# A change to a kernel

A Trainium2 kernel in raw Bass. Each change is traced through the code before it is run; then its result is given, and at the end why.

## The inputs

The reference program's inputs, by name, type and shape:

~~~text
x: float32 [1250, 512]
src: int32 [20000]
dst: int32 [20000]
edge_attr_4: float32 [20000, 4]
L0_gnn_W: float32 [512, 512]
L0_gnn_W_edge: float32 [4, 512]
L0_gnn_att_src: float32 [4, 128]
L0_gnn_att_dst: float32 [4, 128]
L0_gnn_att_edge: float32 [4, 128]
L0_gnn_bias: float32 [512]
L0_gnn_gamma: float32 [512]
L0_gnn_beta: float32 [512]
L0_mix_Wq: float32 [512, 512]
L0_mix_bq: float32 [512]
L0_mix_Wk: float32 [512, 512]
L0_mix_bk: float32 [512]
L0_mix_Wv: float32 [512, 512]
L0_mix_bv: float32 [512]
L0_mix_Wo: float32 [512, 512]
L0_mix_bo: float32 [512]
L0_ffn_rc_w1: float32 [512, 512, 3]
L0_ffn_rc_b1: float32 [512]
L0_ffn_rc_w2: float32 [10, 512, 3]
L0_ffn_rc_b2: float32 [10]
L0_ffn_sh_w1: float32 [256, 512, 9]
L0_ffn_sh_b1: float32 [256]
L0_ffn_sh_w2: float32 [512, 256, 1]
L0_ffn_sh_b2: float32 [512]
L0_ffn_e_w1: float32 [10, 512, 256]
L0_ffn_e_b1: float32 [10, 256]
L0_ffn_e_w2: float32 [10, 256, 512]
L0_ffn_e_b2: float32 [10, 512]
L0_ffn_ln_g: float32 [512]
L0_ffn_ln_b: float32 [512]
~~~

## The kernel

This version passes the check below. Parts that the changes do not touch are left out, as marked.

~~~python
from contextlib import ExitStack
import concourse.bass as bass
from concourse import mybir
F32 = mybir.dt.float32
F32R = mybir.dt.float32r
I32 = mybir.dt.int32
ALU = mybir.AluOpType
ACT = mybir.ActivationFunctionType
AX = mybir.AxisListType
P = 128
N = 1250
D = 512
KT = D // P
NT = -(-N // P)
NP = NT * P
LAST = N - (NT - 1) * P
SPANS = [(0, 512), (512, 512), (1024, N - 1024)]
FULL_SPANS = [(0, 512), (512, 512), (1024, NP - 1024)]
# ... lines 19 to 26 left out
XE, HID = 10, 256
HT = HID // P
RC_TAPS, SH_TAPS = 3, 9
PAD = SH_TAPS // 2
# ... lines 31 to 33 left out
SS = 4
# ... lines 35 to 39 left out
        self.eng, self.sem, self.done = eng, sem, 0
# ... lines 41 to 44 left out
def rows(t):
    return P if t < NT - 1 else LAST
def layer(nc, a, out):
# ... lines 48 to 55 left out
    with ctx:
        def keep(name, shape, dt=F32):
            return ctx.enter_context(nc.sbuf_tensor(name, shape, dt))
        ident = keep("ident", [P, P])
        ones = keep("ones", [P, P])
        x1 = keep("x1", [P, NT, D])
# ... lines 62 to 65 left out
        def gkeep(name, shape, dt=F32):
            return gat.enter_context(nc.sbuf_tensor(name, shape, dt))
# ... lines 68 to 72 left out
        before = gkeep("before", [P, P])
        mix = ExitStack()
        ctx.enter_context(mix)
        def mkeep(name, shape, dt=F32):
            return mix.enter_context(nc.sbuf_tensor(name, shape, dt))
# ... lines 78 to 80 left out
        with ExitStack() as s:
            def sb(name, shape, dt=F32):
                return s.enter_context(nc.sbuf_tensor(name, shape, dt))
            semaphores = []
            def sem(name):
                semaphores.append(nc.alloc_semaphore(name))
                return semaphores[-1]
# ... lines 88 to 102 left out
            row = sb("row", [P, 2, D + GH])
# ... lines 104 to 143 left out
            with nc.Block() as block:
                @block.sync
                def _(sp):
                    sp.dma_start(x1[:, 0:NT - 1, :], a["x"][0:(NT - 1) * P, :].rearrange("(t p) d -> p t d", p=P)).then_inc(s_x, 16)
                    sp.wait_ge(s_zero, 1)
                    sp.dma_start(x1[0:LAST, NT - 1, :], a["x"][(NT - 1) * P:N, :]).then_inc(s_x, 16)
                    sp.dma_start(w_gat[:], a["gat_w"].rearrange("(k p) o -> p k o", p=P)).then_inc(s_w, 16)
                    sp.dma_start(att[:, 0, :], a["att_src"].rearrange("h c -> (h c)").partition_broadcast(P)).then_inc(s_w, 16)
                    sp.dma_start(att[:, 1, :], a["att_dst"].rearrange("h c -> (h c)").partition_broadcast(P)).then_inc(s_w, 16)
# ... lines 153 to 157 left out
                    sp.dma_start(b_v[:], a["bv"].partition_broadcast(P)).then_inc(s_wq, 16)
# ... lines 159 to 162 left out
                    sp.dma_start(att_edge[:], a["att_edge"].rearrange("h c -> (h c)").partition_broadcast(P)).then_inc(s_in, 16)
# ... lines 164 to 176 left out
                def _(pool):
                    step = Steps(pool, s_p)
                    pool.memset(x1[:, NT - 1, :], 0.0).then_inc(s_zero, 1)
# ... lines 180 to 192 left out
                def _(dve):
# ... lines 194 to 213 left out
                    for t in range(NT):
                        if t >= 2:
                            dve.wait_ge(s_tr, t - 1)
                        dve.tensor_scalar(xn[:, t % 2, :], x1[:, t, :], mv[:, t, 0:1], rstd[:, t:t + 1],
                                          ALU.subtract, ALU.mult).then_inc(s_xn, 1)
# ... lines 219 to 256 left out
                    for m in range(KT):
                        for j, (at, n) in enumerate(FULL_SPANS):
# ... lines 259 to 262 left out
                            dve.tensor_tensor(q_t[:, m, at:at + n], q_t[:, m, at:at + n], ksum[:, i % 2, 0:n],
                                              ALU.mult).then_inc(s_ks_out, 1)
# ... lines 265 to 346 left out
        class Attention:
            def __init__(self, s, phase):
                def sb(name, shape, dt=F32):
                    return s.enter_context(nc.sbuf_tensor(f"{name}_{phase}", shape, dt))
                def psum(name):
                    return s.enter_context(nc.psum_tensor(f"{name}_{phase}", [P, 512], F32))
                def sem(name):
                    return s.enter_context(nc.semaphore(f"{name}_{phase}"))
# ... lines 355 to 391 left out
            def tile_logits(self, pe, made, i):
                t, j = TILES[i]
                at, n = SPANS[j]
# ... lines 395 to 400 left out
            def max_row(self, pe, made, j):
                at, n = FULL_SPANS[j]
# ... lines 403 to 409 left out
            def score(self, pe, h, b, u):
                j, m = UNITS[u]
                at, n = FULL_SPANS[j]
# ... lines 413 to 465 left out
            def finish(self, dve, h, b, j, pair):
                at, n = FULL_SPANS[j]
# ... lines 468 to 471 left out
                dve.tensor_tensor(att_out[b * MD:(b + 1) * MD, bass.ds(pair, 1), at:at + n], self.raw[0:MD, r, 0:n],
                                  self.inv[:, r, 0:n], ALU.mult).then_inc(self.s_att, 1)
# ... lines 474 to 494 left out
            def row(self, act, made, b, j):
                at, n = FULL_SPANS[j]
                act.wait_ge(self.s_row, made * 3 + (j + 1))
                act.copy(q_now[b][MD:MD + 1, at:at + n], self.logits_nm[0:1, 0:n]).then_inc(self.s_rowc, 1)
# ... lines 499 to 502 left out
            def copy_sums(self, act, h, b, j):
                n = FULL_SPANS[j][1]
# ... lines 505 to 507 left out
            def act_unit(self, act, p, b, u):
                h = p * 2 + b
                j, m = UNITS[u]
                n = FULL_SPANS[j][1]
# ... lines 512 to 514 left out
                act.activation(self.prob[0:rows(m), u % 3, 0:n], self.logits_mn[u % 2][0:rows(m), 0:n],
# ... lines 516 to 551 left out
        with ExitStack() as s:
            def sb(name, shape, dt=F32):
                return s.enter_context(nc.sbuf_tensor(name, shape, dt))
            def sem(name):
                return s.enter_context(nc.semaphore(name))
# ... lines 557 to 571 left out
            s_lg = sem("logits_ready")
# ... lines 573 to 576 left out
            with nc.Block() as block:
                @block.sync
                def _(sp):
                    def load(k, c):
                        sp.dma_start(targets[k][:], a["dst_row"][bass.ds(c * P, P)].partition_broadcast(P)).then_inc(s_row[k], 16)
# ... lines 582 to 587 left out
                def _(pool):
                    def copy_index(k, c):
                        pool.tensor_copy(src_now[k][:], idx_i[:, bass.ds(c, 1), 0]).then_inc(s_idx, 1)
                    def gather(k):
                        pool.indirect_dma_start(source_now[k][:], None, source_table,
                                                bass.IndirectOffsetOnAxis(ap=src_now[k][:], axis=0)).then_inc(s_got[k], 16)
                    def store(k):
                        pool.indirect_dma_start(max_table, bass.IndirectOffsetOnAxis(ap=key_now[k][:], axis=0),
# ... lines 596 to 623 left out
                def _(dve):
                    def first_edges(p, i):
# ... lines 626 to 628 left out
                        dve.tensor_scalar(other[k][:], targets[k][:], dst_f[:, bass.ds(c, 1)], NEG, ALU.not_equal, ALU.mult)
                        dve.scalar_tensor_tensor(out=scratch_f[k][:], in0=targets[k][:], scalar=dst_f[:, bass.ds(c, 1)], in1=before[:],
                                                 op0=ALU.is_equal, op1=ALU.mult, accum_out=earlier[k][:]).then_inc(s_first, 1)
                    def logits(p, i):
                        dve.wait_ge(s_got[i % GS], (p * (PAIR // GS) + i // GS) * 16 + 16)
                        dve.tensor_tensor(logit_now[i % SS][:], source_now[i % GS][:], logit[:, bass.ds(p * PAIR + i, 1), :],
                                          ALU.add).then_inc(s_lg, 1)
                    def maxima(p, i):
# ... lines 637 to 641 left out
                        dve.scalar_tensor_tensor(out=key_now[k][:], in0=earlier[k][:], scalar=SKIP,
                                                 in1=key[:, bass.ds(c, 1)], op0=ALU.mult, op1=ALU.add)
                        dve.scalar_tensor_tensor(out=row_idx[:, bass.ds(c, 1)], in0=earlier[k][:], scalar=SKIP,
                                                 in1=dst_f[:, bass.ds(c, 1)], op0=ALU.mult, op1=ALU.add)
# ... lines 646 to 659 left out
                def _(act):
                    def keep_logits(p, i):
                        act.wait_ge(s_lg, p * PAIR + (i + 1))
                        act.copy(logit[:, bass.ds(p * PAIR + i, 1), :], logit_now[i % SS][:]).then_inc(s_lc, 1)
# ... lines 664 to 669 left out
                def _(pe):
                    def spread_logits(p, i):
                        c, k = p * PAIR + i, i % SS
                        pe.wait_ge(s_lg, c + 1)
                        pe.wait_ge(s_mx, p * PAIR + max(i - 1, 0))
                        for h in range(GH):
                            ins = pe.matmul(spread[i % 2][:, h, :], logit_now[k][:, h:h + 1].broadcast_to([P, P]), ident[:],
# ... lines 677 to 683 left out
        with ExitStack() as s:
            def sb(name, shape, dt=F32):
                return s.enter_context(nc.sbuf_tensor(name, shape, dt))
            def sem(name):
                return s.enter_context(nc.semaphore(name))
# ... lines 689 to 699 left out
            with nc.Block() as block:
# ... lines 701 to 720 left out
                def _(dve):
# ... lines 722 to 729 left out
                    dve.scalar_tensor_tensor(out=target[:, :, GH:2 * GH], in0=node_max[:], scalar=SLOPE, in1=node_max[:],
                                             op0=ALU.mult, op1=ALU.max).then_inc(s_tg, 1)
        with ExitStack() as s:
            def sb(name, shape, dt=F32):
                return s.enter_context(nc.sbuf_tensor(name, shape, dt))
            def sem(name):
                return s.enter_context(nc.semaphore(name))
# ... lines 737 to 758 left out
            s_add = [sem(f"sums_{k}_added") for k in range(SS)]
            with nc.Block() as block:
                @block.sync
                def _(sp):
                    def load(k, c):
                        sp.dma_start(targets[k][:], a["dst_row"][bass.ds(c * P, P)].partition_broadcast(P)).then_inc(s_row[k], 16)
# ... lines 765 to 768 left out
                def _(pool):
                    def copy_indices(k, c):
                        pool.tensor_copy(idx_now[k][:], idx_i[:, bass.ds(c, 1), :]).then_inc(s_idx, 1)
                    def gather(k):
                        pool.indirect_dma_start(target_now[k][:], None, target_table,
                                                bass.IndirectOffsetOnAxis(ap=idx_now[k][:, 1:2], axis=0)).then_inc(s_got[k], 16)
                        pool.indirect_dma_start(feat[k][:], None, feature_table,
                                                bass.IndirectOffsetOnAxis(ap=idx_now[k][:, 0:1], axis=0)).then_inc(s_got[k], 16)
                    def add(k):
                        pool.indirect_dma_start(sums_table[k], bass.IndirectOffsetOnAxis(ap=row_now[k][:], axis=0),
                                                summed_sb[k][:], None, bounds_check=NP - 1, oob_is_err=False,
                                                compute_op=ALU.add).then_inc(s_add[k], 16)
# ... lines 781 to 804 left out
                    for k in range(SS):
                        pool.wait_ge(s_add[k], 16 * CH // SS)
                @block.vector
                def _(dve):
                    def exponents(p, i):
                        c, k, g = p * PAIR + i, i % SS, i % GS
                        dve.wait_ge(s_row[k], (p * (PAIR // SS) + i // SS) * 16 + 16)
                        dve.tensor_scalar(same[k][:], targets[k][:], dst_f[:, bass.ds(c, 1)], None, ALU.is_equal).then_inc(s_same, 1)
                        dve.wait_ge(s_got[g], (p * (PAIR // GS) + i // GS) * 32 + (GOT + 32))
                        dve.tensor_tensor(expo[k][:], logit[:, bass.ds(c, 1), :], target_now[g][:, 0:GH], ALU.add).then_inc(s_ch, 1)
                        dve.wait_ge(s_ch, c * 3 + 1)
                        dve.scalar_tensor_tensor(out=expo[k][:], in0=expo[k][:], scalar=SLOPE, in1=expo[k][:],
                                                 op0=ALU.mult, op1=ALU.max).then_inc(s_ch, 1)
                        dve.wait_ge(s_ch, c * 3 + 2)
                        dve.tensor_tensor(expo[k][:], expo[k][:], target_now[g][:, GH:2 * GH], ALU.subtract).then_inc(s_ch, 1)
                    def messages(p, i):
# ... lines 821 to 823 left out
                        dve.tensor_tensor(f, f, weight[i % SS][:].unsqueeze(2).broadcast_to([P, GH, GC]), ALU.mult).then_inc(s_msg, 1)
                    def weight_sums(p, i):
                        c, k = p * PAIR + i, i % SS
                        dve.wait_ge(s_add[k], (p * (PAIR // SS) + i // SS) * 16)
                        dve.tensor_copy(row_now[k][:], row_idx[:, bass.ds(c, 1)])
# ... lines 829 to 840 left out
                def _(act):
                    def copy_sums(p, i):
                        c, k, turn = p * PAIR + i, i % SS, p * (PAIR // SS) + i // SS
                        act.wait_ge(s_add[k], turn * 16)
# ... lines 845 to 870 left out
        with ExitStack() as s:
            def sb(name, shape, dt=F32):
                return s.enter_context(nc.sbuf_tensor(name, shape, dt))
            def sem(name):
                return s.enter_context(nc.semaphore(name))
# ... lines 876 to 882 left out
            with nc.Block() as block:
                @block.sync
                def _(sp):
                    sp.dma_start(w_o[:], a["wo_t"].rearrange("(k p) o -> p k o", p=P)).then_inc(s_w, 16)
                    sp.dma_start(b_o[:], a["bo"].partition_broadcast(P)).then_inc(s_w, 16)
# ... lines 888 to 898 left out
                def _(dve):
                    dve.wait_ge(s_w, 32)
                    for t in range(NT):
                        dve.tensor_tensor(x1[:, t, :], x1[:, t, :], b_o[:], ALU.add).then_inc(s_b, 1)
                    for t in range(NT):
                        dve.wait_ge(s_b, t + 1)
                        dve.wait_ge(s_m, t + 1)
                        dve.tensor_tensor(x1[:, t, :], x1[:, t, :], ps[t % 2][:], ALU.add).then_inc(s_x, 1)
        mix.close()
        gat.close()
        with ExitStack() as s:
            def sb(name, shape, dt=F32):
                return s.enter_context(nc.sbuf_tensor(name, shape, dt))
            def sem(name):
                return s.enter_context(nc.semaphore(name))
# ... lines 914 to 935 left out
            with nc.Block() as block:
                @block.sync
                def _(sp):
                    for t in range(NT):
# ... lines 940 to 944 left out
                        if t == 0:
                            for dst, name in ((bias, "gat_bias"), (gamma, "gamma"), (beta, "beta")):
                                sp.dma_start(dst[:], a[name].partition_broadcast(P)).then_inc(s_c, 16)
                @block.vector
                def _(dve):
                    step = Steps(dve, s_d)
                    dve.memset(eps_bn[:], BN_EPS).then_inc(s_eps, 1)
                    for t in range(NT):
# ... lines 953 to 961 left out
                        step(dve.tensor_tensor(f, f, weight[:, b, :].unsqueeze(2).broadcast_to([P, GH, GC]), ALU.mult))
# ... lines 963 to 968 left out
                    for t in range(NT):
                        dve.scalar_tensor_tensor(out=node[:, t, :], in0=mean_ps[:], scalar=-1.0 / N, in1=node[:, t, :],
                                                 op0=ALU.mult, op1=ALU.add).then_inc(s_node, 1)
                    dve.wait_ge(s_dev, 1)
                    step(dve.reciprocal(scale[:], scale[:]))
                    step(dve.tensor_tensor(scale[:], scale[:], gamma[:], ALU.mult))
                    for t in range(NT):
                        dve.wait_ge(s_sq, t + 1)
                        step(dve.tensor_tensor(node[:, t, :], node[:, t, :], scale[:], ALU.mult))
                        step(dve.tensor_tensor(node[:, t, :], node[:, t, :], beta[:], ALU.add))
                        dve.tensor_tensor(x1[:, t, :], x1[:, t, :], node[:, t, :], ALU.add)
                @block.tensor
                def _(pe):
                    for t in range(NT):
                        pe.wait_ge(s_free, t + 1)
                        ins = pe.matmul(mean_ps[:], ones[0:rows(t), :], node[0:rows(t), t, :], start=(t == 0), stop=(t == NT - 1))
                    ins.then_inc(s_mean, 1)
                    for t in range(NT):
                        pe.wait_ge(s_sq, t + 1)
                        pe.matmul(var_ps[:], ones[0:rows(t), :], square[0:rows(t), t % 2, :], start=(t == 0),
# ... lines 989 to 999 left out
        with ExitStack() as s:
            def sb(name, shape, dt=F32):
                return s.enter_context(nc.sbuf_tensor(name, shape, dt))
            def sem(name):
                return s.enter_context(nc.semaphore(name))
            HALO = NP + 2 * PAD
# ... lines 1006 to 1012 stand in the diff
            w_f32 = [sb(f"w_f32_{b}", [P, 2 * EW]) for b in range(2)]
            w_split = [[sb(f"w_{part}_{b}", [P, 2 * EW], F32R) for part in ("hi", "lo")] for b in range(2)]
            rc_b1 = sb("rc_b1", [P, KT])
            rc_b2 = sb("rc_b2", [P, XE])
            sh_b1 = sb("sh_b1", [P, HT])
# ... lines 1018 to 1033 stand in the diff
            negative = rc_act[:, 1 + HT, 0:1024].rearrange("p (b n) -> p b n", b=2)
            stats = sb("f_stats", [P, 6])
            mv = sb("f_mv", [P, NT, 2])
            std = sb("f_std", [P, NT])
            rstd = sb("f_rstd", [P, NT])
            up = [s.enter_context(nc.psum_tensor(f"up{b}", [P, 512], F32)) for b in range(6)]
            down = [s.enter_context(nc.psum_tensor(f"down{b}", [P, 512], F32)) for b in range(2)]
            s_cw = [sem(f"conv_weights_{b}_loaded") for b in range(2)]
            s_chi = sem("conv_weights_high_ready")
            s_clo = sem("conv_weights_low_ready")
            s_bias = sem("biases_loaded")
            s_exp = [sem(f"expert_{b}_loaded") for b in range(2)]
# ... lines 1046 to 1051 stand in the diff
            s_yn = sem("yn_ready")
            s_tr = sem("yn_transposed")
            s_yh = sem("yn_t_high_ready")
            s_yt = sem("yn_t_low_ready")
            s_part = sem("conv_portion_used")
            s_unit = sem("hidden_unit_ready")
            s_act = sem("hidden_unit_activated")
# ... lines 1059 to 1063 left out
            s_lg = sem("router_logits_ready")
# ... lines 1065 to 1070 left out
            s_dn = sem("token_tile_ready")
            s_add = sem("token_tile_added")
# ... lines 1073 to 1075 left out
            PORTIONS = [("rc_w1", m, 0) for m in range(KT)] + [("sh_w1", m, 3 * r) for m in range(HT) for r in range(3)]
            NPOR = len(PORTIONS)
            CONV = (KT + HT) * 3
            EU = HT * 3
# ... lines 1080 to 1084 left out
            def conv_view(w):
                return w[:, 0:CW].rearrange("p (j k o) -> p j k o", j=RC_TAPS, k=KT)
            def layer_view(w, j):
                return w[:, j * EW:(j + 1) * EW].rearrange("p (k o) -> p k o", k=KT if j == 0 else HT)
            with nc.Block() as block:
                @block.sync
                def _(sp):
                    def portion(n):
                        name, m, tap = PORTIONS[n]
                        sp.dma_start(conv_view(w_f32[n % 2]), a[name][m, tap:tap + RC_TAPS].rearrange("j (k p) o -> p j k o", p=P)).then_inc(s_cw[n % 2], 16)
                    for n in range(2):
                        portion(n)
# ... lines 1097 to 1108 stand in the diff
                        portion(n)
                    def expert(b, e):
                        sp.dma_start(layer_view(w_f32[b], 0), a["e_w1"][bass.ds(e, 1), :, :].rearrange("e (k p) o -> p (e k) o", p=P)).then_inc(s_exp[b], 16)
                        sp.dma_start(layer_view(w_f32[b], 1), a["e_w2"][bass.ds(e, 1), :, :].rearrange("e (k p) o -> p (e k) o", p=P)).then_inc(s_exp[b], 16)
                        sp.dma_start(e_b1[b][:], a["e_b1_cols"][bass.ds(e, 1), :, :].rearrange("e p k -> p (e k)")).then_inc(s_exp[b], 16)
                    for b in range(2):
                        sp.wait_ge(s_clo, NPOR - 1 + b)
                        expert(b, b)
                    with sp.Fori(1, XE // 2) as u:
                        for b in range(2):
                            sp.wait_ge(s_elo[0], u * 2 + (b - 1))
                            sp.wait_ge(s_elo[1], u * 2 + (b - 1))
                            sp.wait_ge(s_h, u * (2 * EU) + (b - 1) * EU)
                            expert(b, u * 2 + b)
                    for t in range(NT):
                        sp.wait_ge(s_out, t + 1)
                        sp.dma_start(out[t * P:t * P + rows(t), :], yn[0:rows(t), t, :]).then_inc(s_st, 16)
# ... lines 1126 to 1131 stand in the diff
                    def split_product(bank, terms, start=True, stop=True):
                        passes = [(w[i], x[j]) for w, x in terms for i, j in ((0, 0), (0, 1), (1, 0))]
                        for n, (w, x) in enumerate(passes):
                            ins = pe.matmul(bank, w, x, start=start and n == 0, stop=stop and n == len(passes) - 1)
                        return ins
                    for t in range(NT):
                        pe.wait_ge(s_yn, t + 1)
                        if t >= 2:
                            pe.wait_ge(s_yt, t - 1)
                        for k in range(KT):
                            ins = pe.transpose(down[t % 2][:, k * P:(k + 1) * P], yn[:, t, k * P:(k + 1) * P], ident[:])
# ... lines 1143 to 1146 left out
                    for n, (name, m, tap) in enumerate(PORTIONS):
# ... lines 1148 to 1153 left out
                        for j, (at, width) in enumerate(SPANS):
# ... lines 1155 to 1157 left out
                            for i in range(RC_TAPS):
                                col = at + PAD - (RC_TAPS if router else SH_TAPS) // 2 + tap + i
                                for k in range(KT):
                                    terms.append(((hi[:, i, k, :], lo[:, i, k, :]),
                                                  (yn_t[0][:, k, col:col + width], yn_t[1][:, k, col:col + width])))
                            ins = split_product(up[3 * (output % 2) + j][:, 0:width], terms, begin, end)
                            if end:
                                ins.then_inc(s_unit, 1)
                            elif j == 2:
# ... lines 1167 to 1181 stand in the diff
                        pe.wait_ge(s_elo[0], e + 1)
                        hi, lo = (layer_view(w, 0) for w in w_split[b])
                        for i in range(EU):
                            m, (at, n) = i // 3, SPANS[i % 3]
                            if isinstance(e, int) and e == 0:
                                pe.wait_ge(s_act, CONV - EU + i + 1)
                            else:
                                pe.wait_ge(s_low, e * EU + (i + 1 - EU))
                            split_product(up[i][:, 0:n], [((hi[:, k, m * P:(m + 1) * P], lo[:, k, m * P:(m + 1) * P]),
                                                           (yn_t[0][:, k, PAD + at:PAD + at + n], yn_t[1][:, k, PAD + at:PAD + at + n]))
                                                          for k in range(KT)]).then_inc(s_unit, 1)
                    def second_layer(b, e):
                        pe.wait_ge(s_ehi[1], e + 1)
                        pe.wait_ge(s_elo[1], e + 1)
                        pe.wait_ge(s_hh, e * EU + EU)
                        pe.wait_ge(s_h, e * EU + EU)
                        hi, lo = (layer_view(w, 1) for w in w_split[b])
                        h_hi, h_lo = h_act[b]
                        for t in range(NT):
                            n = rows(t)
                            pe.wait_ge(s_add, e * NT + (NT + t - 1))
                            split_product(down[t % 2][0:n, :], [((h_hi[:, k, t * P:t * P + n], h_lo[:, k, t * P:t * P + n]),
                                                                 (hi[:, k, :], lo[:, k, :])) for k in range(HT)]).then_inc(s_dn, 1)
                    first_layer(0, 0)
                    pe.wait_ge(s_gate, 1)
                    for q in range(3):
                        if q == 2:
                            pe.wait_ge(s_gtc, 1)
                        for t in range(4 * q, min(4 * q + 4, NT)):
                            ins = pe.transpose(down[q % 2][0:XE + 1, (t % 4) * P:(t % 4 + 1) * P], gates[:, t, :], ident[:])
# ... lines 1212 to 1214 left out
                    for t in range(NT):
                        if t >= 2:
                            pe.wait_ge(s_add, t - 1)
                        n = rows(t)
                        for k in range(HT):
                            pe.matmul(down[t % 2][0:n, :], sh_act[:, k, t * P:t * P + n], sh_w2[:, k, :], start=(k == 0), stop=False)
                        pe.matmul(down[t % 2][0:n, :], gates_t[:, t * P:t * P + n], out_bias[:], start=False, stop=True).then_inc(s_dn, 1)
                    with pe.Fori(0, XE // 2 - 1) as u:
# ... lines 1223 to 1226 left out
                    first_layer(1, XE - 1)
                    second_layer(0, XE - 2)
                    second_layer(1, XE - 1)
                @block.scalar
                def _(act):
# ... lines 1232 to 1242 left out
                    def split_expert(b, e, turn, j):
# ... lines 1244 to 1246 left out
                        elif j == 0:
                            act.wait_ge(s_unit, e * EU + (CONV - EU))
                        else:
                            act.wait_ge(s_dn, e * NT)
                        act.copy(w_split[b][0][:, j * EW:(j + 1) * EW], w_f32[b][:, j * EW:(j + 1) * EW]).then_inc(s_ehi[j], 1)
                    act.wait_ge(s_stat, 1)
                    act.activation(std[:], mv[:, :, 1], ACT.Sqrt, bias=eps_ln[:]).then_inc(s_std, 1)
                    split_conv(0)
                    split_conv(1)
                    act.wait_ge(s_zero, 3)
                    for t in range(NT):
                        n = rows(t)
# ... lines 1259 to 1265 stand in the diff
                        if router or tap == SH_TAPS - 3:
                            for j, (at, width) in enumerate(SPANS):
                                act.wait_ge(s_unit, i + 1)
                                bank = up[3 * ((m if router else KT + m) % 2) + j][:, 0:width]
                                if router:
                                    act.activation(rc_act[:, m, PAD + at:PAD + at + width], bank, ACT.Gelu,
                                                   bias=rc_b1[:, m:m + 1]).then_inc(s_act, 1)
                                else:
                                    act.activation(sh_act[:, m, at:at + width], bank, ACT.Silu,
# ... lines 1275 to 1285 left out
                    def hidden(b, e):
                        for i in range(EU + 2):
                            if i < EU:
                                m, n = i // 3, SPANS[i % 3][1]
                                need(act, s_h, e * EU + (i - 2))
                                act.wait_ge(s_unit, e * EU + (CONV + i + 1))
                                act.activation(hidden_f32[:, i % 3, 0:n], up[i][:, 0:n], ACT.Relu,
                                               bias=e_b1[b][:, m:m + 1]).then_inc(s_act, 1)
                            if 0 <= i - 1 < EU:
                                n = SPANS[(i - 1) % 3][1]
                                act.wait_ge(s_low, e * EU + i)
                                act.activation(negative[:, (i - 1) % 2, 0:n], negative[:, (i - 1) % 2, 0:n], ACT.Exp).then_inc(s_ex, 1)
                            if 0 <= i - 2 < EU:
                                m, (at, n) = (i - 2) // 3, SPANS[(i - 2) % 3]
                                if i == 2 and not (isinstance(e, int) and e < 2):
                                    act.wait_ge(s_dn, e * NT)
                                act.wait_ge(s_elu, e * EU + (i - 1))
                                act.copy(h_act[b][0][:, m, at:at + n], hidden_f32[:, (i - 2) % 3, 0:n]).then_inc(s_hh, 1)
                    hidden(0, 0)
                    split_expert(1, 1, 0, 1)
                    split_expert(0, 2, 1, 0)
                    hidden(1, 1)
                    split_expert(0, 2, 1, 1)
                    split_expert(1, 3, 1, 0)
                    with act.Fori(1, XE // 2 - 1) as u:
                        hidden(0, u * 2)
                        split_expert(1, u * 2 + 1, u, 1)
                        split_expert(0, u * 2 + 2, u + 1, 0)
                        hidden(1, u * 2 + 1)
                        split_expert(0, u * 2 + 2, u + 1, 1)
                        split_expert(1, u * 2 + 3, u + 1, 0)
                    hidden(0, XE - 2)
                    split_expert(1, XE - 1, XE // 2 - 1, 1)
                    hidden(1, XE - 1)
# ... lines 1320 to 1322 left out
                def _(dve):
# ... lines 1324 to 1328 left out
                    def split_expert(b, e, j):
                        cols = slice(j * EW, (j + 1) * EW)
# ... lines 1331 to 1333 left out
                    dve.memset(rc_act[:], 0.0).then_inc(s_zero, 1)
                    for t in range(NT):
                        step(dve.bn_stats(stats[:], x1[:, t, :]))
# ... lines 1337 to 1342 left out
                    for part in range(2):
                        dve.tensor_copy(yn_t[part][:], rc_act[:]).then_inc(s_zero, 1)
# ... lines 1345 to 1347 left out
                    def to_columns(t):
                        n = rows(t)
                        dve.wait_ge(s_yh, t + 1)
                        cols = slice(PAD + t * P, PAD + t * P + n)
                        dve.tensor_tensor(yn_t[1][:, :, cols], down[t % 2][:].rearrange("p (k n) -> p k n", k=KT)[:, :, 0:n],
                                          yn_t[0][:, :, cols], ALU.subtract).then_inc(s_yt, 1)
                    for t in range(NT):
                        dve.tensor_scalar(yn[:, t, :], x1[:, t, :], mv[:, t, 0:1], rstd[:, t:t + 1],
                                          ALU.subtract, ALU.mult).then_inc(s_yn, 1)
                        if t >= 1:
                            to_columns(t - 1)
# ... lines 1359 to 1367 stand in the diff
                        dve.wait_ge(s_lg, t + 1)
                        dve.tensor_tensor(logits[:, t, :], down[t % 2][:, 0:XE], rc_b2[:], ALU.add).then_inc(s_lgc, 1)
                    dve.wait_ge(s_lgc, NT)
                    def spread(v):
                        return v.unsqueeze(2).broadcast_to([P, NT, XE])
                    for r, hot in enumerate((first, second)):
                        step(dve.tensor_reduce(top[:, r, :], logits[:], AX.X, ALU.max))
                        step(dve.tensor_tensor(place, logits[:], spread(top[:, r, :]), ALU.not_equal))
                        step(dve.scalar_tensor_tensor(out=place, in0=place, scalar=float(XE), in1=number,
                                                      op0=ALU.mult, op1=ALU.add))
                        step(dve.tensor_reduce(which[:], place, AX.X, ALU.min))
                        step(dve.tensor_tensor(hot, number, spread(which[:]), ALU.is_equal))
                        if r == 0:
                            step(dve.scalar_tensor_tensor(out=logits[:], in0=hot, scalar=NEG, in1=logits[:],
                                                          op0=ALU.mult, op1=ALU.add))
# ... lines 1383 to 1386 left out
                    step(dve.tensor_tensor(share[:, 1, :], share[:, 1, :], share[:, 0, :], ALU.mult))
                    step(dve.tensor_tensor(first, first, spread(share[:, 0, :]), ALU.mult))
                    step(dve.tensor_tensor(second, second, spread(share[:, 1, :]), ALU.mult))
                    step(dve.memset(gates[:, :, XE:XE + 1], 1.0))
                    dve.tensor_tensor(gates[:, :, 0:XE], first, second, ALU.add).then_inc(s_gate, 1)
                    for n in range(GATES_AT + 2, NPOR):
                        split_conv(n)
# ... lines 1394 to 1400 stand in the diff
                                need(dve, s_elu, e * EU + (i - 1))
# ... lines 1402 to 1407 stand in the diff
                                dve.scalar_tensor_tensor(out=hidden_f32[:, r, 0:n], in0=negative[:, (i - 1) % 2, 0:n], scalar=-1.0,
                                                         in1=hidden_f32[:, r, 0:n], op0=ALU.add, op1=ALU.add).then_inc(s_elu, 1)
                            if 0 <= i - 2 < EU:
                                m, (at, n) = (i - 2) // 3, SPANS[(i - 2) % 3]
# ... lines 1412 to 1425 stand in the diff
                        dve.wait_ge(s_gt, q + 1)
                        dve.tensor_copy(gates_t[:, q * 512:q * 512 + n], down[q % 2][0:XE + 1, 0:n]).then_inc(s_gtc, 1)
                    for t in range(NT):
                        n = rows(t)
                        dve.wait_ge(s_dn, t + 1)
# ... lines 1431 to 1455 stand in the diff
                        ins = dve.bn_aggr(mv[:, t, :], stats[:])
                        if t == NT - 1:
                            ins.then_inc(s_stat, 1)
                        else:
                            step(ins)
                    dve.wait_ge(s_std, 2)
                    step(dve.reciprocal(rstd[:], std[:]))
                    for t in range(NT):
                        step(dve.tensor_scalar(yn[:, t, :], yn[:, t, :], mv[:, t, 0:1], rstd[:, t:t + 1], ALU.subtract, ALU.mult))
                        step(dve.tensor_tensor(yn[:, t, :], yn[:, t, :], ln_g[:], ALU.mult))
                        dve.tensor_tensor(yn[:, t, :], yn[:, t, :], x1[:, t, :], ALU.add).then_inc(s_out, 1)
def lay_out(v):
# ... lines 1468 to 1475 left out
    return {
# ... lines 1477 to 1484 left out
        "rc_w1": c(v["L0_ffn_rc_w1"].reshape(KT, P, D, RC_TAPS).transpose(0, 3, 2, 1)), "rc_b1": v["L0_ffn_rc_b1"],
        "rc_w2": c(v["L0_ffn_rc_w2"].transpose(2, 1, 0)), "rc_b2": v["L0_ffn_rc_b2"],
        "sh_w1": c(v["L0_ffn_sh_w1"].reshape(HT, P, D, SH_TAPS).transpose(0, 3, 2, 1)), "sh_b1": v["L0_ffn_sh_b1"],
        "sh_w2": c(v["L0_ffn_sh_w2"][:, :, 0].T), "sh_b2": v["L0_ffn_sh_b2"],
        "e_w1": v["L0_ffn_e_w1"], "e_b1_cols": c(v["L0_ffn_e_b1"].reshape(XE, HT, P).transpose(0, 2, 1)), "e_w2": v["L0_ffn_e_w2"], "e_b2": v["L0_ffn_e_b2"],
        "ln_g": v["L0_ffn_ln_g"], "ln_b": v["L0_ffn_ln_b"],
# ... lines 1491 to 1498 left out
    ins = {name: nc.dram_tensor(f"in_{name}", v.shape, mybir.dt.from_np(v.dtype), kind="ExternalInput").ap()
           for name, v in laid.items()}
# ... lines 1501 to 1504 left out
~~~

## The check

Each version is built for the chip and then run in the instruction-level simulator with its race detector on. The run must end, and the outputs must be finite and agree with the reference within bounds. A version can fail by a data race, a semaphore race, a deadlock, NaN or inf, wrong values, a read of memory that it has not written, or a refusal by the build. The simulator fills memory that was never written with NaN and refuses most reads of bytes that still belong to an earlier tile. The race detector takes semaphore waits and drains, with what follows from them, as order. Queue order serves between TensorE's matmuls and transposes, except in the row-tile case below; on another engine it does not order a compute instruction's write after an earlier compute instruction's read, whatever the distance. It also counts as data races, when nothing orders them, two engines on one PSUM bank and 32-partition quadrant, reads included; two matmuls from different row tiles of one tiling mode into one bank and quadrant; and two Pool instructions in which different Q7 cores both read or both write the same 16 partitions, the cores being counted from each operand's start partition. A wait on an engine's compute instruction covers its earlier compute instructions. Most reads of SBUF or PSUM bytes last written under another tensor's name are refused, padding included.

## Change 1, to the kernel above

~~~diff
--- before.py
+++ after.py
@@ -1006,7 +1006,7 @@
             yn = sb("yn", [P, NT, D])
             yn_t = [sb(f"yn_t_{part}", [P, KT, HALO], F32R) for part in ("hi", "lo")]
             rc_act = sb("rc_act", [P, KT, HALO])
-            rc_w2 = sb("rc_w2", [P, RC_TAPS, KT, XE])
+            rc_w2 = sb("rc_w2", [P, KT, RC_TAPS * 32])
             sh_w2 = sb("sh_w2", [P, HT, D])
             CW = RC_TAPS * KT * P
             EW = KT * HID
@@ -1018,16 +1018,17 @@
             e_b1 = [sb(f"e_b1_{b}", [P, HT]) for b in range(2)]
             out_bias = sb("out_bias", [XE + 1, D])
             ln_g = sb("ln_g", [P, D])
-            ln_b = sb("ln_b", [P, D])
             h_act = [[sb(f"h_{part}_{b}", [P, HT, N], F32R) for part in ("hi", "lo")] for b in range(2)]
             hidden_f32 = sb("hidden_f32", [P, 3, 512])
             logits = sb("logits", [P, NT, XE])
-            first, second, place, number = (hidden_f32[:, i // 2, i % 2 * 256:i % 2 * 256 + NT * XE]
-                                            .rearrange("p (t e) -> p t e", e=XE) for i in range(4))
             number_i = sb("number_i", [P, NT, XE], I32)
             top = sb("top", [P, 2, NT])
             which = sb("which", [P, NT])
             share = sb("share", [P, 2, NT])
+            first, second, place, number = (rc_act[:, 1 + HT, i * 128:i * 128 + NT * XE].rearrange("p (t e) -> p t e", e=XE)
+                                            for i in range(4))
+            ln_b = hidden_f32[:, 2, :]
+            tap_out = hidden_f32[0:RC_TAPS * 32].rearrange("p a b -> p (a b)")[:, 0:HALO]
             gates = sb("gates", [P, NT, XE + 1])
             gates_t = rc_act[0:XE + 1, 0, 0:N]
             sh_act = rc_act[:, 1:1 + HT, 0:N]
@@ -1046,6 +1047,9 @@
             s_ehi = [sem(f"expert_layer_{j}_high_ready") for j in range(2)]
             s_elo = [sem(f"expert_layer_{j}_low_ready") for j in range(2)]
             s_iota = sem("expert_numbers_ready")
+            s_wz = sem("router_weights_zeroed")
+            s_tap = sem("tap_outputs_ready")
+            s_tapc = sem("tap_outputs_copied")
             s_zero = sem("halos_zeroed")
             s_stat = sem("variance_of_x1_then_z_ready")
             s_std = sem("deviation_of_x1_then_z_ready")
@@ -1097,12 +1101,14 @@
                     with nc.allow_non_contiguous_dma(reason="small vectors, one number for a partition"):
                         sp.dma_start(rc_b1[:], a["rc_b1"].rearrange("(k p) -> p k", p=P)).then_inc(s_bias, 16)
                         sp.dma_start(sh_b1[:], a["sh_b1"].rearrange("(k p) -> p k", p=P)).then_inc(s_bias, 16)
-                        sp.dma_start(rc_w2[:], a["rc_w2"].rearrange("j (k p) o -> p j k o", p=P)).then_inc(s_bias, 16)
+                        sp.wait_ge(s_wz, 1)
+                        for j in range(RC_TAPS):
+                            sp.dma_start(rc_w2[:, :, 32 * j:32 * j + XE], a["rc_w2"][j].rearrange("(k p) o -> p k o", p=P)).then_inc(s_bias, 16)
                     sp.dma_start(rc_b2[:], a["rc_b2"].partition_broadcast(P)).then_inc(s_bias, 16)
                     sp.dma_start(out_bias[0:XE, :], a["e_b2"]).then_inc(s_bias, 16)
                     sp.dma_start(out_bias[XE:XE + 1, :], a["sh_b2"].partition_broadcast(1)).then_inc(s_bias, 16)
                     sp.dma_start(ln_g[:], a["ln_g"].partition_broadcast(P)).then_inc(s_bias, 16)
-                    sp.dma_start(ln_b[:], a["ln_b"].partition_broadcast(P)).then_inc(s_bias, 16)
+                    sp.dma_start(ln_b, a["ln_b"].partition_broadcast(P)).then_inc(s_bias, 16)
                     sp.dma_start(sh_w2[:], a["sh_w2"].rearrange("(k p) o -> p k o", p=P)).then_inc(s_bias, 16)
                     for n in range(2, NPOR):
                         sp.wait_ge(s_clo, n - 1)
@@ -1126,6 +1132,7 @@
                     sp.wait_ge(s_st, 16 * NT)
                 @block.gpsimd
                 def _(pool):
+                    pool.memset(rc_w2[:], 0.0).then_inc(s_wz, 1)
                     pool.iota(number_i[:], pattern=[[0, NT], [1, XE]], base=0, channel_multiplier=0).then_inc(s_iota, 1)
                 @block.tensor
                 def _(pe):
@@ -1167,15 +1174,23 @@
                                 ins.then_inc(s_part, 1)
                         if n == ROUTE_AFTER:
                             pe.wait_ge(s_act, KT * 3)
-                            pe.wait_ge(s_bias, 144)
+                            pe.wait_ge(s_bias, 176)
+                            for j, (at, width) in enumerate(FULL_SPANS):
+                                if j == 2:
+                                    pe.wait_ge(s_tapc, 2)
+                                for k in range(KT):
+                                    ins = pe.matmul(down[j % 2][0:RC_TAPS * 32, 0:width], rc_w2[:, k, :], rc_act[:, k, PAD + at:PAD + at + width],
+                                                    start=(k == 0), stop=(k == KT - 1))
+                                ins.then_inc(s_tap, 1)
+                            pe.wait_ge(s_tapc, 4)
                             for t in range(NT):
                                 if t >= 2:
                                     pe.wait_ge(s_lgc, t - 1)
                                 for j in range(RC_TAPS):
                                     col = t * P + PAD - RC_TAPS // 2 + j
-                                    for k in range(KT):
-                                        ins = pe.matmul(down[t % 2][:, 0:XE], rc_act[:, k, col:col + P], rc_w2[:, j, k, :],
-                                                        start=(j == 0 and k == 0), stop=(j == RC_TAPS - 1 and k == KT - 1))
+                                    rows_j = slice(32 * j, 32 * j + XE)
+                                    ins = pe.matmul(down[t % 2][:, 0:XE], tap_out[rows_j, col:col + P], ident[rows_j, rows_j],
+                                                    start=(j == 0), stop=(j == RC_TAPS - 1))
                                 ins.then_inc(s_lg, 1)
                     def first_layer(b, e):
                         pe.wait_ge(s_ehi[0], e + 1)
@@ -1259,7 +1274,7 @@
                         act.wait_ge(s_tr, t + 1)
                         act.copy(yn_t[0][:, :, PAD + t * P:PAD + t * P + n],
                                  down[t % 2][:].rearrange("p (k n) -> p k n", k=KT)[:, :, 0:n]).then_inc(s_yh, 1)
-                    act.wait_ge(s_bias, 144)
+                    act.wait_ge(s_bias, 176)
                     i = 0
                     for n, (name, m, tap) in enumerate(PORTIONS):
                         router = name == "rc_w1"
@@ -1359,9 +1374,14 @@
                     to_columns(NT - 1)
                     for n in range(GATES_AT + 2):
                         split_conv(n)
-                    dve.wait_ge(s_bias, 144)
-                    for t in range(NT):
-                        step(dve.tensor_tensor(x1[:, t, :], x1[:, t, :], ln_b[:], ALU.add))
+                    dve.wait_ge(s_bias, 176)
+                    for t in range(NT):
+                        step(dve.tensor_tensor(x1[:, t, :], x1[:, t, :], ln_b, ALU.add))
+                    dve.memset(tap_out, 0.0).then_inc(s_tapc, 1)
+                    for j, (at, width) in enumerate(FULL_SPANS):
+                        dve.wait_ge(s_tapc, j + 1)
+                        dve.wait_ge(s_tap, j + 1)
+                        dve.tensor_copy(tap_out[:, PAD + at:PAD + at + width], down[j % 2][0:RC_TAPS * 32, 0:width]).then_inc(s_tapc, 1)
                     dve.wait_ge(s_iota, 1)
                     step(dve.tensor_copy(number, number_i[:]))
                     for t in range(NT):
@@ -1394,7 +1414,7 @@
                     split_expert(0, 0, 0)
                     split_expert(0, 0, 1)
                     split_expert(1, 1, 0)
-                    def hidden(b, e):
+                    def hidden(b, e, before=None):
                         for i in range(EU + 2):
                             if i < EU:
                                 m, n = i // 3, SPANS[i % 3][1]
@@ -1402,6 +1422,8 @@
                                 dve.wait_ge(s_act, e * EU + (CONV + i + 1))
                                 dve.tensor_scalar(negative[:, i % 2, 0:n], up[i][:, 0:n], e_b1[b][:, m:m + 1], 0.0,
                                                   ALU.add, ALU.min).then_inc(s_low, 1)
+                            if before is not None and i >= EU:
+                                add(before, i - EU)
                             if 0 <= i - 1 < EU:
                                 n, r = SPANS[(i - 1) % 3][1], (i - 1) % 3
                                 dve.wait_ge(s_ex, e * EU + i)
@@ -1412,14 +1434,17 @@
                                 dve.wait_ge(s_hh, e * EU + (i - 1))
                                 dve.tensor_tensor(h_act[b][1][:, m, at:at + n], hidden_f32[:, (i - 2) % 3, 0:n],
                                                   h_act[b][0][:, m, at:at + n], ALU.subtract).then_inc(s_h, 1)
-                    def add(e):
-                        for t in range(NT):
-                            n = rows(t)
-                            dve.wait_ge(s_dn, e * NT + (NT + t + 1))
-                            dve.wait_ge(s_add, e * NT + (t + 1))
-                            dve.scalar_tensor_tensor(out=yn[0:n, t, :], in0=down[t % 2][0:n, :],
-                                                     scalar=gates[0:n, t, bass.ds(e, 1)], in1=yn[0:n, t, :],
-                                                     op0=ALU.mult, op1=ALU.add).then_inc(s_add, 1)
+                    def add(e, t):
+                        n = rows(t)
+                        dve.wait_ge(s_dn, e * NT + (NT + t + 1))
+                        dve.wait_ge(s_add, e * NT + (t + 1))
+                        dve.scalar_tensor_tensor(out=yn[0:n, t, :], in0=down[t % 2][0:n, :],
+                                                 scalar=gates[0:n, t, bass.ds(e, 1)], in1=yn[0:n, t, :],
+                                                 op0=ALU.mult, op1=ALU.add).then_inc(s_add, 1)
+                    def hidden_and_add(b, e, before):
+                        hidden(b, e, before)
+                        for t in range(2, NT):
+                            add(before, t)
                     hidden(0, 0)
                     for q in range(3):
                         n = SPANS[q][1]
@@ -1431,25 +1456,21 @@
                         dve.tensor_tensor(yn[0:n, t, :], yn[0:n, t, :], down[t % 2][0:n, :], ALU.add).then_inc(s_add, 1)
                     split_expert(1, 1, 1)
                     split_expert(0, 2, 0)
-                    hidden(1, 1)
-                    add(0)
+                    hidden_and_add(1, 1, 0)
                     split_expert(0, 2, 1)
                     split_expert(1, 3, 0)
                     with dve.Fori(1, XE // 2 - 1) as u:
-                        hidden(0, u * 2)
-                        add(u * 2 - 1)
+                        hidden_and_add(0, u * 2, u * 2 - 1)
                         split_expert(1, u * 2 + 1, 1)
                         split_expert(0, u * 2 + 2, 0)
-                        hidden(1, u * 2 + 1)
-                        add(u * 2)
+                        hidden_and_add(1, u * 2 + 1, u * 2)
                         split_expert(0, u * 2 + 2, 1)
                         split_expert(1, u * 2 + 3, 0)
-                    hidden(0, XE - 2)
-                    add(XE - 3)
+                    hidden_and_add(0, XE - 2, XE - 3)
                     split_expert(1, XE - 1, 1)
-                    hidden(1, XE - 1)
-                    add(XE - 2)
-                    add(XE - 1)
+                    hidden_and_add(1, XE - 1, XE - 2)
+                    for t in range(NT):
+                        add(XE - 1, t)
                     dve.wait_ge(s_add, (XE + 1) * NT)
                     for t in range(NT):
                         step(dve.bn_stats(stats[:], yn[:, t, :]))
~~~

### Trace

1. The hunks, in order.
- `rc_w2` becomes [128, 4, 96], one 32-column group per tap.
- `ln_b` becomes the view `hidden_f32[:, 2, :]`; `first, second, place, number` move into `rc_act[:, 3, i*128:i*128+100]`; `tap_out` is `hidden_f32[0:96]` flattened, columns 0:1288 (HALO = 1280 + 8).
- New semaphores `s_wz`, `s_tap`, `s_tapc`.
- SP waits for `s_wz`, issues three `rc_w2` DMAs in place of one, and loads `ln_b` into the view.
- Pool zeroes `rc_w2` and increments `s_wz`.
- PE waits `s_bias` 176, runs three span matmul groups into `down[j % 2][0:96]`, then three matmuls per tile with `tap_out[rows_j]` and `ident[rows_j, rows_j]`.
- ACT waits `s_bias` 176.
- DVE waits 176, zeroes `tap_out`, copies three spans out of `down`.
- `hidden` gains `before`; `add` takes one tile; `hidden_and_add` replaces each pair of calls.

2. Count of `s_bias`. The DMAs are `rc_b1`, `sh_b1`, three of `rc_w2`, `rc_b2`, two of `out_bias`, `ln_g`, `ln_b`, `sh_w2`: 11 × 16 = 176. The old list had 9 × 16 = 144. Only the total is waited for, so all three waits mean every load has landed.

3. `rc_w2`. Do the DMAs race the memset? `sp.wait_ge(s_wz, 1)` stands before them. They write columns 0:10, 32:42, 64:74; the rest hold Pool's zeros, and PE reads all 96 after `s_bias` 176, which follows from `s_wz`. The runs are 40 bytes and lie inside `allow_non_contiguous_dma`. The Pool memset and `iota` touch different tensors.

4. `ln_b` against `tap_out`. Flat columns 1024:1536 are `ln_b`; `tap_out` covers 0:1288, so 1024:1288 overlap on partitions 0 to 95. The adds `step(dve.tensor_tensor(x1..., ln_b, ALU.add))` read these bytes, and `dve.memset(tap_out, 0.0)` follows on the same engine: a write after a read, which queue order does not settle. The body of `Steps` is left out; the printed `self.eng, self.sem, self.done` and its use between dependent instructions point to an increment and a wait after each instruction, which would order the memset. The verdict does not rest on this. Both views carry the name `hidden_f32`, so no foreign-name read arises.

5. `s_tap` and `s_tapc`. The memset gives `s_tapc` = 1, copies j = 0, 1, 2 give 2, 3, 4. Copy j waits `s_tapc` ≥ j+1 (the memset or previous copy) and `s_tap` ≥ j+1. PE span 0 writes `down[0]`, span 1 `down[1]`, span 2 `down[0]` after `s_tapc` ≥ 2, which is copy 0 finished. Widths are 512, 512, 256; destinations 4:516, 516:1028, 1028:1284. Halo columns 0:4 and 1284:1288 keep the zeros. `pe.wait_ge(s_tapc, 4)` covers all of it before the tile loop. Span 0 takes the place of the old first logits write into `down[0]`, behind the same waits.

6. Deadlock on these waits? PE at `n == ROUTE_AFTER` now needs DVE past `split_conv(GATES_AT + 1)`. The passing code already made PE wait `s_lgc` ≥ 1 at t = 2 at this point, and DVE increments `s_lgc` after that same loop, so the new waits add no edge that DVE cannot reach first.

7. Values. Span matmuls give, on partition 32j + o, the sum over k of `rc_w2` tap j times `rc_act[:, k, ...]`; columns of `rc_act` from PAD + N = 1254 on hold the memset zeros. The tile matmul computes `tap_out[rows_j, col:col+128].T @ ident[rows_j, rows_j]`, a [128, 10] result. `col` = 128t + 3 + j: t = 0 reads 3:131 to 5:133, t = 9, j = 2 reads 1157:1285, inside 1288. The sum over j equals the old convolution.

8. The tile matmuls and the array. For j = 0, 1, 2, `rows_j` is 0:10, 32:42, 64:74. Both operands start at partition 32j with K = 10. The Trainium skill, "TensorE: Matmul & The Clock Gate", states that the row position of a tile follows the partition where `lhsT` and `rhs` start, at 0, 32, 64 or 96, and that small-K matmuls in distinct row groups run concurrently. The operands are therefore legal, and the three matmuls sit in row tiles (0,0), (32,0), (64,0), all of the same size. All three write `down[t % 2][:, 0:XE]`: one bank, partitions 0 to 127, all four quadrants, 10 fp32 columns. Does anything order them? The `for j` loop holds no wait, and the only increment is `ins.then_inc(s_lg, 1)` after j = 2. The Trainium skill, "PSUM — Partial Sum Buffer", states that different row tiles may not access one bank at the same time, that software must synchronise them, and that such writes raise the collision error from four columns up. The check states that queue order does not serve across row tiles and counts two such matmuls into one bank and quadrant as a race. At t = 0, the pair j = 0 and j = 1 into `down[0]` is such a pair, on every schedule.

9. The moved `first, second, place, number`. They lie in `rc_act[:, 3, 0:484]`, which is router channel m = 3, read by PE in the span matmuls at k = 3. The first write, `tensor_copy(number, number_i[:])`, comes after DVE waited `s_tap` ≥ 3, which covers all PE reads, and these followed `s_act` ≥ 12. `negative` shares the bytes; its first write in `hidden(0, 0)` follows the read of `first` and `second` in the `s_gate` instruction on DVE. The wait `s_act` ≥ 19 needs unit 19 from `first_layer(0, 0)`, which PE issues before `pe.wait_ge(s_gate, 1)`. Whether later `split_conv` or `split_expert` increments give the order is in lines left out. This place comes after step 8 in any case.

10. `hidden_f32` reuse by ACT. The Relu writes wait `s_unit` ≥ 19, a PE instruction after the reads of `tap_out`, so those reads are covered.

11. `hidden_and_add`. In `hidden(1, 1, 0)`, `add(0, 0)` runs at i = 6 and `add(0, 1)` at i = 7, waiting `s_dn` ≥ 11 and 12. PE's `second_layer` for e = 0 needs `s_h` ≥ 6 (from `hidden(0, 0)`), `s_elo[1]` ≥ 1 and `s_add` ≥ 9, 10, all issued earlier on DVE. ACT's wait `s_dn` ≥ e·NT at i = 2 needs, for e = 2, count 20, tile 9 of expert 0, which needs `s_add` ≥ 18 from adds that precede DVE's `hidden` for e = 2. `s_add` still rises once per tile in the order t = 0 to 9, ending at 110. The order of PE's loop body is left out; the printed tail puts `first_layer(e+1)` before `second_layer(e)`, which DVE has released through `s_low` by i = 5. No cycle appears.

12. Weighing. Counts, values and deadlock checks close. Steps 4 and 9 depend on unseen lines, and either would also be a data race. The certain fault is step 8: matmuls from row tiles at partitions 0, 32 and 64 write the same bank and quadrants of `down[0]` with no wait between them. The forecast is a data race reported at the first logits tile, with a refusal by the build of that accumulation as the lesser possibility.

Verdict before the run: it fails with a data race (chance of passing: 5 in 100).

### Result

The version failed with a data race.

~~~text
PsumBankConflict: PSUM bank conflict (core 0): PE WRITE(down0) and the earlier PE WRITE(down0) both use PSUM bank 6, partitions 0-31, and nothing orders them: the earlier instruction is PE instruction #2770 and engine PE is only synchronized with PE instructions through #2769. PSUM collision: two Tensor Engine matmuls from different row tiles (stationary operands at SBUF partitions 0 and 32, tiling mode 32x128) write the same PSUM bank quadrant (partitions 0-127 and 0-127) without ordering. The PE array runs different row tiles of one tiling mode concurrently; on trn2 this is NRT error 1004 (PSUM_COLLISION) at 4 or more fp32 columns per matmul and silently wrong sums at 1-2 columns.
Prior Instruction I-14962 :  PE Matmult wait:S[tap_outputs_copied]>=4 out=[dt.float32@down0_set:[[512, 128], [1, 10]]] in=[dt.float32@ident_set:[[128, 10], [1, 10]], dt.float32@hidden_f32_set+3:[[1536, 10], [1, 128]]] start_tensor_calc=True stop_tensor_calc=False tile_size=(32, 128) tile_position=(0, 0) 
Current Instruction I-14963 :  PE Matmult out=[dt.float32@down0_set:[[512, 128], [1, 10]]] in=[dt.float32@ident_set+4128:[[128, 10], [1, 10]], dt.float32@hidden_f32_set+49156:[[1536, 10], [1, 128]]] start_tensor_calc=False stop_tensor_calc=False tile_size=(32, 128) tile_position=(32, 0) 
~~~

## Trying a fix

Step 8 found this fault: I-14962 (j = 0, position (0, 0)) and I-14963 (j = 1, (32, 0)) both write `down0`, bank 6. The taps need one row tile: contracting all 96 rows lets queue order serve, while `ident[0:RC_TAPS * 32, rows_j]` still picks one tap.

~~~diff
--- before.py
+++ after.py
@@ -1190,5 +1190,5 @@
                                     col = t * P + PAD - RC_TAPS // 2 + j
                                     rows_j = slice(32 * j, 32 * j + XE)
-                                    ins = pe.matmul(down[t % 2][:, 0:XE], tap_out[rows_j, col:col + P], ident[rows_j, rows_j],
+                                    ins = pe.matmul(down[t % 2][:, 0:XE], tap_out[:, col:col + P], ident[0:RC_TAPS * 32, rows_j],
                                                     start=(j == 0), stop=(j == RC_TAPS - 1))
                                 ins.then_inc(s_lg, 1)
~~~

With K = 96 every tap matmul starts at partition 0 in the full-height mode, so queue order serves. The other rows meet zeros of `ident` and are finite: the memset and the span copies write all 96 partitions. No count or space changes. Hidden risks are steps 4 and 9, where left-out `Steps` and split helpers likely give the order, and the interleaved adds of step 11. These chains look closed, so passing is likely. Chance of passing: 86 in 100.

The patched version passed the check.

The pass bears out that full-height tap matmuls cure the conflict and that no second fault hid behind it; the patched version was not run on a chip. The three matmuls per tile, the stacked `rc_w2` and every wait stay as the change had them. Given up is the overlap of the three row tiles. The printed lines show no other place to mend. On `Steps` and the split helpers the forecast guessed at left-out lines, marked likely.

## Why change 1 failed

The deciding rule is in the Trainium skill, "PSUM — Partial Sum Buffer": different row tiles may not access one bank at once, and software must order them. A chip would be harmed (not run): 10 fp32 columns exceeds the four from which that page reports error 1004.

The original kernel wrote the same bank with `rc_act[:, k, col:col + P]` on all 128 partitions, one row tile, where queue order suffices.

The trace in hindsight. Step 8 decided it: the pair that it named is the pair reported.

Steps 4, 9 and 11 rested on left-out lines: the body of `Steps`, the split helpers and PE's loop body. The patched version keeps `dve.memset(tap_out, 0.0)` after the `ln_b` adds of step 4, `first, second, place, number` in `rc_act` as in step 9, and the interleaved adds of step 11. The simulator accepted all three there, which settles nothing about the chip. The refusal by the build, which step 12 ranked as the lesser possibility, did not occur: the kernel built and ran up to the conflict.

To carry over. When a change makes small-K matmuls take their operands from slices starting at partitions 0, 32, 64 or 96, check whether two of them from different row tiles write the same PSUM bank and quadrant with no wait that orders them. Queue order on TensorE does not order the writes of different row tiles of one tiling mode into one bank and quadrant, even within one accumulation group.
